# A change to a kernel

A Trainium2 kernel in raw Bass. Each change is traced through the code before it is run; then its result is given, and at the end why.

## The inputs

From the reference program:

~~~python
kernel_name = 'mk_prb_d2_jaxref_r4_de5c35'
~~~

The reference program's inputs, by name, type and shape:

~~~text
L0_attn_x: float32 [8, 512, 256]
L0_attn_Wq: float32 [256, 1024]
L0_attn_Wk: float32 [256, 1024]
L0_attn_Wv: float32 [256, 1024]
L0_attn_Wproj: float32 [1024, 256]
L0_attn_q_rms_w: float32 [64]
L0_attn_k_rms_w: float32 [64]
L0_attn_omega: float32 [16]
L0_attn_u: float32 [16, 64]
L0_ffn_gate_w: float32 [32, 256]
L0_ffn_gate_b: float32 [32]
L0_ffn_w1: float32 [32, 257, 1024]
L0_ffn_w2: float32 [32, 1025, 256]
L1_attn_W_K: float32 [256, 256]
L1_attn_W_V: float32 [256, 256]
L1_attn_W1: float32 [64, 256]
L1_attn_W2: float32 [256, 64]
L1_attn_m1: float32 [64, 256]
L1_attn_m2: float32 [256, 64]
L1_ffn_router_w: float32 [16, 256]
L1_ffn_router_b: float32 [16]
L1_ffn_w1: float32 [1024, 256]
L1_ffn_b1: float32 [1024]
L1_ffn_w2: float32 [256, 1024]
L1_ffn_b2: float32 [256]
~~~

## The kernel

This version passes the check below. Parts that the changes do not touch are left out, as marked.

~~~python
import math
from collections import namedtuple
from contextlib import ExitStack
import concourse.bass as bass
import concourse.mybir as mybir
F32 = mybir.dt.float32
F32R = mybir.dt.float32r
U32 = mybir.dt.uint32
ALU = mybir.AluOpType
ACT = mybir.ActivationFunctionType
AX = mybir.AxisListType
P = 128
# ... lines 13 to 18 left out
        self.sem = ctx.enter_context(nc.semaphore(name))
    def at(self, turn, n=None):
        n = self.per if n is None else n
        return max(turn * (self.per * self.unit) + n * self.unit, 0)
# ... lines 23 to 25 left out
        self.sem = ctx.enter_context(nc.semaphore(name))
# ... lines 27 to 42 left out
def build(nc, t, out):
    x_in = t["L0_attn_x"]
    B, T, C = x_in.shape
    NT = T // P
    KC = C // P
    H, D = t["L0_attn_u"].shape
    HP = H // 2
    E = t["L0_ffn_gate_w"].shape[0]
    F = t["L0_ffn_w1"].shape[2]
# ... lines 52 to 56 left out
    GRP = P // E
    assert (B, T, C, H, D, E, F) == (8, 512, 256, 16, 64, 32, 1024) and GRP == 4
# ... lines 59 to 64 left out
    with ExitStack() as whole:
        def sb_in(ctx):
            return lambda name, shape, dt=F32: ctx.enter_context(nc.sbuf_tensor(name, shape, dt))
# ... lines 68 to 83 left out
        g = dict(nc=nc, B=B, T=T, C=C, NT=NT, KC=KC, H=H, D=D, HP=HP, E=E, F=F, NB=NB, HC=HC, M1=M1, TOPK=TOPK, GRP=GRP,
# ... lines 85 to 90 left out
def attention_constants(g, ctx):
    KC, HP, NT, T, C, H, D = (g[k] for k in ("KC", "HP", "NT", "T", "C", "H", "D"))
# ... lines 93 to 105 left out
    tokens, early = share(
# ... lines 107 to 110 left out
    return dict(
# ... lines 112 to 118 left out
        **tokens, **early,
        qaug=sb("qaug", [P, T], F32R),
        kaug=sb("kaug", [P, T], F32R),
        ag=sb("ag", [P, NT, D + 4], F32R),
# ... lines 123 to 125 left out
    KC, C, HC, M1, NB = (g[k] for k in ("KC", "C", "HC", "M1", "NB"))
# ... lines 127 to 132 left out
def routing_tiles(g):
    NT, C, KC, E, T, H, D = (g[k] for k in ("NT", "C", "KC", "E", "T", "H", "D"))
    SLOTS = 3
    return (
# ... lines 137 to 145 left out
        ("stats", [P, SLOTS, NT, 6], F32),
        ("mv", [P, SLOTS, NT, 2], F32),
        ("var", [P, SLOTS, NT], F32),
        ("rstd", [P, SLOTS, NT], F32),
        ("shift", [P, SLOTS, NT], F32),
# ... lines 151 to 160 left out
        ("pickT", [P, NT, E], F32),
        ("raw_w", [P, KC, 3, H * D], F32),
        ("u_in", [P, H, D], F32),
        ("kw", [P, D], F32),
        ("ss", [P, H], F32),
        ("slope", [P, H], F32),
        ("om", [P, H], F32),
        ("e0", [P, H], F32),
        ("l0", [P, H], F32),
        ("gk", [P, KC, H], F32),
        ("qk_w", [P, 2], F32))
def route_tokens(nc, t, g, ctx, tiles, bank):
    B, T, C, NT, KC, E, H, D = (g[k] for k in ("B", "T", "C", "NT", "KC", "E", "H", "D"))
    ident, merged, half = g["ident"], g["merged"], g["half"]
    xnT_hi_d, xnT_lo_d, pick_d = g["xnT_hi_d"], g["xnT_lo_d"], g["pick_d"]
    w_hi, w_lo, wp_hi, wp_lo, mask, pos, omega, q_scale = (g[k] for k in (
        "w_hi", "w_lo", "wp_hi", "wp_lo", "mask", "pos", "omega", "q_scale"))
    c_hi, c_lo, qaug, kaug, ag, tok, bias2 = (g[k] for k in ("c_hi", "c_lo", "qaug", "kaug", "ag", "tok", "bias2"))
    slopes = alibi_slopes(H)
    SLOTS = 3
    gate_in, gT_hi, gT_lo, gate_b, stats, mv, var, rstd, shift, xT_hi, xT_lo = (tiles[k] for k in (
        "gate_in", "gT_hi", "gT_lo", "gate_b", "stats", "mv", "var", "rstd", "shift", "xT_hi", "xT_lo"))
    x, xn = [tiles[f"x_in{u}"] for u in range(SLOTS)], [tiles[f"xn_{u}"] for u in range(SLOTS)]
    logits, top8, left, nmax, expd, den, rden, pick, pickT = (tiles[k] for k in (
        "logits", "top8", "left", "nmax", "expd", "den", "rden", "pick", "pickT"))
    raw_w, u_in, kw, tmp, ss, slope, om, e0, l0, gk, qk_w, qaug32 = (tiles[k] for k in (
        "raw_w", "u_in", "kw", "tmp", "ss", "slope", "om", "e0", "l0", "gk", "qk_w", "qaug32"))
    bT, bL, bP, bM = (bank[2:4], bank[4:6]), bank[6], bank[7][:, 0:P], bank[7][:, P:]
    ev = lambda name, per, unit=1: Signal(ctx, nc, "r_" + name, per, unit)
    gate_load, gate_t, gate_copied = ev("gate_load", 2, 16), ev("gate_t", 1), ev("gate_copied", 2)
    load = [ev(f"load{u}", 1, 16) for u in range(SLOTS)]
    store, store_p = [ev(f"store{u}", 2, 16) for u in range(2)], [ev(f"store_p{u}", 1, 16) for u in range(2)]
    u_load, qk_load, w_load = ev("u_load", 3, 16), ev("qk_load", 4, 16), ev("w_load", 3, 16)
    stat, agg, var_done = ev("stat", NT), ev("agg", NT), ev("var_done", 1)
    rstd_done, shift_done = ev("rstd_done", 2), ev("shift_done", 1)
    xn_done, hi_done, lo_done = ev("xn_done", NT), ev("hi_done", KC), ev("lo_done", KC)
    topped, nmax_done, left_done, rden_done = ev("topped", 1), ev("nmax_done", 1), ev("left_done", 1), ev("rden_done", 1)
    kept_done, pick_done, merged_done, pickT_done = (
        ev("kept_done", 1), ev("pick_done", 1), ev("merged_done", 1), ev("pickT_done", 1))
    pe_xT, pe_gate, pe_pickT, pe_merged = ev("pe_xT", KC), ev("pe_gate", 1), ev("pe_pickT", 1), ev("pe_merged", 1)
    logits_done, exp_done, w_hi_done, w_lo_done = ev("logits_done", 1), ev("exp_done", 1), ev("w_hi_done", 1), ev("w_lo_done", 1)
    u_sq, u_ss, u_kw, u_max, e_in, e_exp, e_log = (
        ev(n, 1) for n in ("u_sq", "u_ss", "u_kw", "u_max", "e_in", "e_exp", "e_log"))
    u_rs, slopes_done, mask_set, small, gk_mul, gk_sum = (
# ... lines 205 to 210 stand in the diff
        def get(b):
            eng.dma_start(x[b % SLOTS][:, :, :], t["L0_attn_x"][b].rearrange("(n p) c -> p n c", p=P)).then_inc(load[b % SLOTS].sem, 16)
        get(0)
        eng.dma_start(gate_in[:, :], t["L0_ffn_gate_w"]).then_inc(gate_load.sem, 16)
        eng.dma_start(gate_b[:, :], t["L0_ffn_gate_b"].unsqueeze(1)).then_inc(gate_load.sem, 16)
        get(1)
        get(2)
        for dst, src in ((u_in[:, :, :], t["L0_attn_u"].partition_broadcast(P)),
                         (kw[:, :], t["L0_attn_k_rms_w"].partition_broadcast(P)),
                         (om[:, :], t["L0_attn_omega"].partition_broadcast(P))):
            eng.dma_start(dst, src).then_inc(u_load.sem, 16)
        for i, name in enumerate(("L0_attn_Wq", "L0_attn_Wk", "L0_attn_Wv")):
            eng.dma_start(raw_w[:, :, i, :], t[name].rearrange("(k p) n -> p k n", p=P)).then_inc(w_load.sem, 16)
        def put(b):
            eng.wait_ge(lo_done.sem, lo_done.at(b))
            if b >= 2:
                eng.dma_start(xnT_hi_d[b], xT_hi[:, b % 2, :, :].bitcast(F32)).then_inc(store[b % 2].sem, 16)
                eng.dma_start(xnT_lo_d[b], xT_lo[:, b % 2, :, :].bitcast(F32)).then_inc(store[b % 2].sem, 16)
        def put_pick(b):
            eng.wait_ge(pick_done.sem, pick_done.at(b))
            eng.dma_start(pick_d[b], pick[:, b % 2, :]).then_inc(store_p[b % 2].sem, 16)
        for b in range(B):
            put(b)
            if b + 3 < B:
                eng.wait_ge(xn_done.sem, xn_done.at(b))
                get(b + 3)
            if b > 0:
                put_pick(b - 1)
        put_pick(B - 1)
        for u in range(2):
            eng.wait_ge(store[u].sem, store[u].at(B // 2 - 2))
            eng.wait_ge(store_p[u].sem, store_p[u].at(B // 2 - 1))
    def tensor(eng, early):
        eng.wait_ge(gate_load.sem, gate_load.at(0))
        for k in range(KC):
            m = eng.transpose(bP[:, k * E:(k + 1) * E], gate_in[:, k * P:(k + 1) * P], ident[0:E, 0:E])
        m.then_inc(gate_t.sem, 1)
        def turn_x(b):
            eng.wait_ge(lo_done.sem, lo_done.at(b - 2))
            eng.wait_ge(xn_done.sem, xn_done.at(b))
            for k in range(KC):
                for n in range(NT):
                    m = eng.transpose(bT[b % 2][k][:, n * P:(n + 1) * P], xn[b % SLOTS][:, n, k * P:(k + 1) * P], ident[:, :])
                m.then_inc(pe_xT.sem, 1)
        def gate(b):
            x_hi, x_lo = split_of(b, c_hi, xT_hi), split_of(b, c_lo, xT_lo)
            eng.wait_ge(gate_copied.sem, gate_copied.at(0))
            eng.wait_ge(logits_done.sem, logits_done.at(b - 1))
            start = True
            for k in range(KC):
                eng.wait_ge(lo_done.sem, lo_done.at(b, k + 1))
                for w, a in ((gT_hi, x_lo), (gT_lo, x_hi), (gT_hi, x_hi)):
                    m = eng.matmul(bL[0:E, :], w[:, k, :], a[:, k, :], start=start,
                                   stop=(k == KC - 1 and w is gT_hi and a is x_hi))
                    start = False
# ... lines 266 to 282 stand in the diff
        gate(0)
        turn_x(1)
        for b in range(B):
            if b + 1 < B:
                gate(b + 1)
            early(b, 0)
            turn_pick(b)
# ... lines 290 to 297 stand in the diff
                eng.dma_start(qk_w[rows, i:i + 1], t[name].unsqueeze(1)).then_inc(qk_load.sem, 16)
        eng.preload_act_table_set("natural_log_exp_and_others")
        def norm(b):
            u = b % SLOTS
            eng.wait_ge(load[u].sem, load[u].at(b // SLOTS))
            eng.wait_ge(shift_done.sem, shift_done.at(b))
            eng.wait_ge(pe_merged.sem, pe_merged.at(b - SLOTS))
            for n in range(NT):
                eng.activation(xn[u][:, n, :], x[u][:, n, :], ACT.Identity, scale=rstd[:, u, n:n + 1],
                               bias=shift[:, u, n:n + 1]).then_inc(xn_done.sem, 1)
        def split_high(b):
            x_hi = split_of(b, c_hi, xT_hi)
            if b >= 4:
                eng.wait_ge(store[b % 2].sem, store[b % 2].at(b // 2 - 2))
                eng.wait_ge(pe_gate.sem, pe_gate.at(b - 2))
            for k in range(KC):
                eng.wait_ge(pe_xT.sem, pe_xT.at(b, k + 1))
                eng.activation(x_hi[:, k, :], bT[b % 2][k][:, :], ACT.Copy).then_inc(hi_done.sem, 1)
        def copy_logits(b):
            eng.wait_ge(gate_load.sem, gate_load.at(0))
            eng.wait_ge(pe_gate.sem, pe_gate.at(b))
            eng.wait_ge(left_done.sem, left_done.at(b - 2))
            eng.wait_ge(exp_done.sem, exp_done.at(b - 2))
            eng.activation(logits[:, b % 2, :], bL[0:E, :], ACT.Identity, bias=gate_b[:, 0:1]).then_inc(logits_done.sem, 1)
        def exp(b):
            eng.wait_ge(nmax_done.sem, nmax_done.at(b))
            eng.wait_ge(pick_done.sem, pick_done.at(b - 1))
# ... lines 325 to 337 stand in the diff
                           raw_w[:, k, i, :].rearrange("p (h n) -> p h n", n=P), ACT.Copy).then_inc(w_hi_done.sem, 1)
        norm(0)
        split_high(0)
        norm(1)
        copy_logits(0)
        for b in range(B):
# ... lines 344 to 350 stand in the diff
                norm(b + 2)
            if b < 6:
                split_weights(b // 2, b % 2)
            if b == 6:
                eng.wait_ge(e_in.sem, e_in.at(0))
                eng.activation(e0[:, :], e0[:, :], ACT.Exp).then_inc(e_exp.sem, 1)
                eng.wait_ge(e_exp.sem, e_exp.at(0))
# ... lines 358 to 365 stand in the diff
            u = b % SLOTS
            eng.wait_ge(var_done.sem, var_done.at(b))
            eng.wait_ge(xn_done.sem, xn_done.at(b - SLOTS))
            eng.tensor_tensor(rstd[:, u, :], var[:, u, :], half[:, 0:NT], ALU.pow).then_inc(rstd_done.sem, 1)
            eng.tensor_scalar(mv[:, u, :, 0], mv[:, u, :, 0], -1.0, None, ALU.mult).then_inc(rstd_done.sem, 1)
            eng.wait_ge(rstd_done.sem, rstd_done.at(b))
            eng.tensor_tensor(shift[:, u, :], mv[:, u, :, 0], rstd[:, u, :], ALU.mult).then_inc(shift_done.sem, 1)
        def split_weights(i, k):
            eng.wait_ge(w_hi_done.sem, w_hi_done.at(2 * i + k))
            eng.tensor_tensor(w_lo[:, k, :, i * P:(i + 1) * P],
                              raw_w[:, k, i, :].rearrange("p (h n) -> p h n", n=P),
                              w_hi[:, k, :, i * P:(i + 1) * P].bitcast(F32), ALU.subtract).then_inc(w_lo_done.sem, 1)
        eng.memset(mask[:, :], 0.0).then_inc(mask_set.sem, 1)
        eng.iota(pos[:, :], pattern=[[P, NT]], base=-(T // 2), channel_multiplier=1,
                 allow_small_or_imprecise_dtypes=True)
        for h in range(H):
            eng.memset(slope[:, h:h + 1], slopes[h]).then_inc(slopes_done.sem, 1)
        eng.wait_ge(mask_set.sem, mask_set.at(0))
        eng.affine_select(out=mask[:, T - P:T], in_=mask[:, T - P:T], compare_op=ALU.is_ge,
                          fill=NEG, base=0, pattern=[[-1, P]], channel_multiplier=1).then_inc(cleared.sem, 1)
        for b in range(3):
            power(b)
        eng.iota(qaug32[:, :], pattern=[[-1, T]], base=T // 2, channel_multiplier=0,
                 allow_small_or_imprecise_dtypes=True).then_inc(aug_set.sem, 1)
        for i, h in enumerate(range(0, P, D)):
            rows = qaug32[h:h + D, :]
            eng.wait_ge(aug_set.sem, aug_set.at(0, 1 + 2 * i))
            eng.affine_select(out=rows, in_=rows, compare_op=ALU.is_ge, fill=1.0, base=1, pattern=[[0, T]],
                              channel_multiplier=-1).then_inc(aug_set.sem, 1)
            eng.wait_ge(aug_set.sem, aug_set.at(0, 2 + 2 * i))
            eng.affine_select(out=rows, in_=rows, compare_op=ALU.is_ge, fill=0.0, base=3, pattern=[[0, T]],
                              channel_multiplier=-1).then_inc(aug_set.sem, 1)
        eng.wait_ge(aug_set.sem, aug_set.at(0, 5))
        for tile in (tok[:, :, :], bias2[:, :], ag[:, :, :].bitcast(F32), kaug[:, :].bitcast(F32), g["backT"][:, :]):
            eng.memset(tile, 0.0).then_inc(cleared.sem, 1)
        for b in range(B):
            if b + 3 < B:
                power(b + 3)
            if b < 6:
                split_weights(b // 2, b % 2)
            if b == 2:
                eng.wait_ge(u_max.sem, u_max.at(0))
                eng.tensor_tensor(ss[:, :], ss[:, :], half[:, 0:H], ALU.pow).then_inc(u_rs.sem, 1)
    def vector(eng, early):
        def moments(b):
            u = b % SLOTS
            eng.wait_ge(load[u].sem, load[u].at(b // SLOTS))
            eng.wait_ge(shift_done.sem, shift_done.at(b - SLOTS))
# ... lines 414 to 426 left out
        def choose(b):
            eng.wait_ge(logits_done.sem, logits_done.at(b))
# ... lines 429 to 443 left out
        def square_u():
            eng.wait_ge(u_load.sem, u_load.at(0))
            eng.tensor_tensor(tmp[:, :, :], u_in[:, :, :], u_in[:, :, :], ALU.mult).then_inc(u_sq.sem, 1)
            eng.scalar_tensor_tensor(e0[:, :], om[:, :], -1.0, om[:, :], ALU.mult, ALU.min).then_inc(e_in.sem, 1)
            eng.wait_ge(u_sq.sem, u_sq.at(0))
            eng.tensor_reduce(ss[:, :], tmp[:, :, :], AX.X, ALU.add).then_inc(u_ss.sem, 1)
        def scale_u():
            eng.tensor_tensor(u_in[:, :, :], u_in[:, :, :],
                              kw[:, :].unsqueeze(1).to_broadcast([P, H, D]), ALU.mult).then_inc(u_kw.sem, 1)
            eng.wait_ge(u_ss.sem, u_ss.at(0))
            eng.tensor_scalar(ss[:, :], ss[:, :], 1e-12, None, ALU.max).then_inc(u_max.sem, 1)
        def gate_keys(k):
            eng.wait_ge(w_load.sem, w_load.at(0))
            eng.wait_ge(u_kw.sem, u_kw.at(0))
            eng.wait_ge(gk_sum.sem, gk_sum.at(k - 1))
            eng.tensor_tensor(tmp[:, :, :], raw_w[:, k, 1, :].rearrange("p (h d) -> p h d", h=H),
                              u_in[:, :, :], ALU.mult).then_inc(gk_mul.sem, 1)
            eng.wait_ge(gk_mul.sem, gk_mul.at(k))
            eng.tensor_reduce(gk[:, k, :], tmp[:, :, :], AX.X, ALU.add).then_inc(gk_sum.sem, 1)
        def finish_gate_keys():
            eng.wait_ge(u_rs.sem, u_rs.at(0))
            for k in range(KC):
                src = gk[:, k, :].rearrange("p (h n) -> p h n", n=2)
                eng.wait_ge(gk_sum.sem, gk_sum.at(k))
                eng.scalar_tensor_tensor(gk[:, k, :], gk[:, k, :], float(D) ** -0.5, ss[:, :], ALU.mult,
                                         ALU.mult).then_inc(gk_done.sem, 1)
                eng.wait_ge(gk_done.sem, gk_done.at(k))
                eng.tensor_copy(w_hi[:, k, :, 3 * P:], src).then_inc(gk_hi.sem, 1)
                eng.wait_ge(gk_hi.sem, gk_hi.at(k))
                eng.tensor_tensor(w_lo[:, k, :, 3 * P:], src, w_hi[:, k, :, 3 * P:].bitcast(F32), ALU.subtract).then_inc(gk_split.sem, 1)
        def finish_omega():
            eng.wait_ge(e_log.sem, e_log.at(0))
            eng.scalar_tensor_tensor(om[:, :], om[:, :], 0.0, l0[:, :], ALU.max, ALU.add).then_inc(tail.sem, 1)
            eng.wait_ge(slopes_done.sem, slopes_done.at(0))
            eng.wait_ge(tail.sem, tail.at(0))
            eng.tensor_tensor(omega[:, :], om[:, :], slope[:, :], ALU.mult).then_inc(ready.sem, 1)
            eng.wait_ge(qk_load.sem, qk_load.at(0))
            eng.scalar_tensor_tensor(q_scale[:, :], qk_w[:, 0:1], float(D) ** -0.5, qk_w[:, 1:2],
                                     ALU.mult, ALU.mult).then_inc(ready.sem, 1)
            eng.wait_ge(aug_set.sem, aug_set.at(0, 5))
            eng.tensor_copy(qaug[:, :], qaug32[:, :]).then_inc(ready.sem, 1)
        moments(0)
        eng.wait_ge(gate_t.sem, gate_t.at(0))
        grid = bP[:, 0:KC * E].rearrange("p (k e) -> p k e", k=KC)
        eng.tensor_copy(gT_hi[:, :, :], grid).then_inc(gate_copied.sem, 1)
        eng.wait_ge(gate_copied.sem, gate_copied.at(0, 1))
        eng.tensor_tensor(gT_lo[:, :, :], grid, gT_hi[:, :, :].bitcast(F32), ALU.subtract).then_inc(gate_copied.sem, 1)
        moments(1)
        split_low(0)
# ... lines 493 to 502 stand in the diff
            if b == 0:
                scale_u()
            if b in (1, 2):
                gate_keys(b - 1)
            if b == 4:
                finish_gate_keys()
            if b == 6:
                finish_omega()
    def weights_ready(eng):
        eng.wait_ge(w_lo_done.sem, w_lo_done.at(5))
        eng.wait_ge(gk_split.sem, gk_split.at(KC - 1))
    def over(eng):
        eng.wait_ge(merged_done.sem, merged_done.at(B - 1))
        eng.wait_ge(w_lo_done.sem, w_lo_done.at(5))
        eng.wait_ge(ready.sem, ready.at(0))
        eng.wait_ge(cleared.sem, cleared.at(0))
        for u in range(2):
            eng.wait_ge(store[u].sem, store[u].at(B // 2 - 2))
            eng.wait_ge(store_p[u].sem, store_p[u].at(B // 2 - 1))
    return Routing(sync, tensor, scalar, gpsimd, vector, weights_ready, over)
def attend(nc, t, out, g):
    B, T, C, NT, KC, H, D, HP, E, F, GRP = (g[k] for k in (
        "B", "T", "C", "NT", "KC", "H", "D", "HP", "E", "F", "GRP"))
    merged, eo_d = g["merged"], g["eo_d"]
    FW = F // GRP
    NF = FW // P
    NTURN = B * HP
    assert E * 2 == NTURN
    HC, M1, NB = g["HC"], g["M1"], g["NB"]
    backT = g["backT"]
    ident = g["ident"]
    xnT_hi_d, xnT_lo_d, x1_d = g["xnT_hi_d"], g["xnT_lo_d"], g["x1_d"]
    w_hi, w_lo, wp_hi, wp_lo, mask, pos, omega, q_scale, W = (g[k] for k in (
        "w_hi", "w_lo", "wp_hi", "wp_lo", "mask", "pos", "omega", "q_scale", "W"))
    xT_hi, xT_lo, qaug, kaug, ag, tok, bias2 = (g[k] for k in ("c_hi", "c_lo", "qaug", "kaug", "ag", "tok", "bias2"))
    off = [P * c * (c + 1) // 2 for c in range(NT + 1)]
    offT = [0, 512, 896, 1152, 1280]
    segT = ((0, 512), (512, 896), (896, 1280))
    AG = D + 4
    with ExitStack() as ctx:
        sb = g["sb_in"](ctx)
        area_raw = sb("area_raw", [P, 2 * NT * W])
        raw = area_raw[:, :].rearrange("p (u n w) -> p u n w", u=2, n=NT)
        area_sq = sb("area_sq", [P, NT * 2 * P])
# ... lines 547 to 557 left out
        routed, scores, hidden, early = share(
# ... lines 559 to 571 left out
        proj_in = early["proj_in"]
# ... lines 573 to 585 left out
        bank = g["banks"](ctx, 8, "at")
        bQ, bR, bS = bank[0:2], bank[2:5], bank[5:8]
        bY, bX, bH = bS
        bP = (bS, [bR[2], bR[0], bR[1]])
        bC = bS + [bR[2], bR[0], bR[1]]
        route = route_tokens(nc, t, g, ctx, dict(
            routed, gate_in=hidT[0:E, :, :].rearrange("p f q -> p (f q)"), tmp=xr[:, :, :].rearrange("p n (h d) -> p (n h) d", d=D),
# ... lines 593 to 632 left out
        at = KC * (C + M1)
# ... lines 634 to 659 left out
        with nc.Block() as block:
# ... lines 661 to 734 left out
            def _(eng):
                def project(j, n):
                    if n == 0:
                        eng.wait_ge(xT_load[(j // HP) % 2].sem, xT_load[(j // HP) % 2].at(j // HP // 2 - 1))
                        eng.wait_ge(raw_A.sem, raw_A.at(j - 1, 2))
                    elif n == 1:
                        eng.wait_ge(raw_A.sem, raw_A.at(j - 1, 3))
                    elif n == 2:
                        eng.wait_ge(raw_D.sem, raw_D.at(j))
                    else:
                        eng.wait_ge(raw_A.sem, raw_A.at(j, 1))
                    start = True
                    for k in range(KC):
                        for a, w in ((xT_lo, w_hi), (xT_hi, w_lo), (xT_hi, w_hi)):
                            m = eng.matmul(bQ[n % 2][:, 0:W], a[:, (j // HP) % 2, k, n * P:(n + 1) * P], w[:, k, j % HP, :],
                                           start=start, stop=(k == KC - 1 and a is xT_hi and w is w_hi))
                            start = False
                    m.then_inc(pe_q.sem, 1)
                def scores(s, c):
                    for q, k, ready in ((qT_hi, kT_hi, k_hi_done), (qT_lo, kT_hi, q_lo_done), (qT_hi, kT_lo, k_lo_done),
# ... lines 755 to 757 left out
                        for h in range(2):
                            i, at = place[c, h]
                            rows = slice(h * D, (h + 1) * D)
# ... lines 761 to 789 left out
                def turn_p(s, h, i):
                    chunks, pe_p = ((0,), (1,), (2, 3))[i], (pe_p0, pe_p1)[h]
                    at = 0
                    for kc in chunks:
                        for c in range(kc, NT):
                            m = eng.transpose(bP[h][i][:, at:at + P],
# ... lines 796 to 810 left out
                def values(s):
# ... lines 812 to 816 left out
                    for kc in range(NT):
                        for j in range(GRP):
                            rows = slice(j * E, (j + 1) * E)
                            m = eng.matmul(bY[rows, kc * P:T], v[:, s % 2, kc, rows], probT[j * E // D][:, offT[kc]:offT[kc + 1]],
# ... lines 821 to 843 left out
                        for j in range(GRP):
                            p = eng.matmul(bX[j * E:(j + 1) * E, 0:C], hidT[:, f, j * E:(j + 1) * E],
                                           w2[:, j * NF + f, :], start=(f == 0), stop=(f == NF - 1))
                    p.then_inc(pe_eo.sem, 1)
                def output(b, n):
                    if n == 0:
                        eng.wait_ge(wp_lo_done.sem, wp_lo_done.at(1))
                        eng.wait_ge(y_done.sem, y_done.at(b * HP + HP - 1))
                    if n >= 2:
                        eng.wait_ge(o_done.sem, o_done.at(b, n - 1))
                    elif b < B - 1:
                        eng.wait_ge(raw_A.sem, raw_A.at(b * HP + HP + 2, n + 2))
                    else:
                        eng.wait_ge(prep_done.sem, prep_done.at(len(jobs) - 2))
                    for h in range(HP):
                        for y, w in ((yT_lo, wp_hi), (yT_hi, wp_lo), (yT_hi, wp_hi)):
                            m = eng.matmul(bQ[n % 2][:, 0:C], y[:, h, n * P:(n + 1) * P], w[:, h, :],
                                           start=(h == 0 and y is yT_lo), stop=(h == HP - 1 and y is yT_hi and w is wp_hi))
                    m.then_inc(pe_o.sem, 1)
                def prepare(s, slot):
                    for n in jobs_at.get((s, slot), ()):
                        dst, width, srcs = jobs[n]
                        if n == 0:
                            eng.wait_ge(g["l1_load"], 3 * 16)
                            eng.wait_ge(w1n_load.sem, w1n_load.at(0))
                            eng.wait_ge(raw_A.sem, raw_A.at(NTURN - 1))
                        if n == 4:
                            eng.wait_ge(w2n_load.sem, w2n_load.at(0))
                        if n == 8:
                            eng.wait_ge(small_load.sem, small_load.at(0))
                        if srcs is None:
                            eng.wait_ge(prep_done.sem, prep_done.at(n - 1))
                        eng.wait_ge(prep_done.sem, prep_done.at(n - 2))
                        if srcs is None:
                            eng.wait_ge(pt1_A.sem, pt1_A.at(NTURN - 1))
                            for k in range(KC):
                                for kk in range(KC):
                                    m = eng.matmul(bR[2][:, k * M1:(k + 1) * M1], wk[:, kk, k * P:(k + 1) * P],
                                                   m1T[:, kk, :], start=(kk == 0), stop=(kk == KC - 1))
                        else:
                            for i, src in enumerate(srcs):
                                rows, cols = src.shape
                                m = eng.transpose(bQ[n % 2][0:cols, i * width:(i + 1) * width], src, ident[0:rows, 0:rows])
                        m.then_inc(pe_prep.sem, 1)
                def early(b, i):
# ... lines 889 to 903 stand in the diff
                project(1, 2)
                project(1, 3)
                route.over(eng)
                for s in range(NTURN + 1):
                    if s < NTURN:
                        all_scores(s)
                    else:
                        eng.wait_ge(y_done.sem, y_done.at(s - 2))
                        eng.wait_ge(eo_done.sem, eo_done.at(E - 1))
                    if s > 0:
                        turn_p0(s - 1)
                    if s + 2 < NTURN:
                        eng.wait_ge(o_done.sem, o_done.at((s - 1) // HP - 1))
                        project(s + 2, 0)
                    prepare(s, 0)
                    if s + 2 < NTURN:
                        project(s + 2, 1)
                    prepare(s, 1)
                    if s > 0:
                        turn_p1(s - 1)
                    if ends_in(s) is not None:
                        turn_hidden(ends_in(s), s)
                    if s + 2 < NTURN:
                        project(s + 2, 2)
                    prepare(s, 2)
                    if s > 0:
                        values(s - 1)
                    if begins_in(s) is not None:
                        hidden(begins_in(s), s)
                    if ends_in(s) is not None:
                        expert_output(ends_in(s), s)
                    if s + 1 < NTURN:
                        if s == 0:
                            eng.wait_ge(maxed.sem, maxed.at(0, 8))
                        turn_q(s + 1)
                        turn_k(s + 1)
                        turn_aug(s + 1)
                    if s + 2 < NTURN:
                        project(s + 2, 3)
                    prepare(s, 3)
                    if 0 < s < NTURN and s % HP == 0:
                        for n in range(NT):
                            output(s // HP - 1, n)
                second.tensor(eng, lambda n: output(B - 1, n))
            @block.scalar
            def _(eng):
                def take_raw(j, n):
                    eng.wait_ge(pe_q.sem, pe_q.at(j, n + 1))
                    if n == 1:
                        eng.wait_ge(v_done.sem, v_done.at(j - 2))
                        eng.wait_ge(norm_done.sem, norm_done.at(j - 2))
                        eng.wait_ge(gate_in.sem, gate_in.at(j - 2))
                    eng.activation(raw[:, j % 2, n, :], bQ[n % 2][:, 0:W], ACT.Copy).then_inc(raw_A.sem, 1)
# ... lines 957 to 962 left out
                def rsqrt(j):
                    eng.wait_ge(ssd.sem, ssd.at(j))
                    eng.activation(lnv[:, :], ss[:, :], ACT.Ln).then_inc(r0_done.sem, 1)
                    eng.wait_ge(newton.sem, newton.at(j - 1))
                    eng.wait_ge(r0_done.sem, r0_done.at(j, 1))
                    eng.activation(r0[:, :], lnv[:, :], ACT.Exp, scale=-0.5).then_inc(r0_done.sem, 1)
                def gate(j):
                    eng.wait_ge(gate_in.sem, gate_in.at(j))
                    eng.wait_ge(gate_g.sem, gate_g.at(j - 1))
                    eng.activation(ge[:, :, :], ge[:, :, :], ACT.Exp).then_inc(gate_exp.sem, 1)
                    eng.wait_ge(gate_exp.sem, gate_exp.at(j, 1))
                    eng.activation(gp[:, :, :], ge[:, :, :], ACT.Ln, bias=1.0).then_inc(gate_exp.sem, 1)
                def copy_q(j):
                    eng.wait_ge(pe_s.sem, pe_s.at(j - 1))
                    eng.wait_ge(pe_t.sem, pe_t.at(j, 1))
                    eng.activation(qT_hi[:, :], bR[0][:, :], ACT.Copy, scale=q_scale[:, 0:1]).then_inc(q_hi_done.sem, 1)
                def copy_k(j):
                    eng.wait_ge(pe_t.sem, pe_t.at(j, 2))
                    eng.activation(kT_hi[:, :], bR[1][:, :], ACT.Copy).then_inc(k_hi_done.sem, 1)
                def copy_aug(j):
                    eng.wait_ge(pe_t.sem, pe_t.at(j, 3))
                    eng.activation(kaug[0:AG, :], bR[2][0:AG, :], ACT.Copy).then_inc(kaug_done.sem, 1)
                def exps(s, c):
                    if c == NT - 1:
                        eng.wait_ge(rec_done.sem, rec_done.at(s - 1))
                    for h in range(2):
                        i = order.index((c, h))
                        eng.wait_ge(maxed.sem, maxed.at(s, i + 1))
                        sl = prob[s % 2][h][:, off[c]:off[c + 1]]
                        eng.activation(sl, sl, ACT.Exp, scale=-1.0, bias=low[:, i:i + 1],
                                       accum_out=den[:, i:i + 1]).then_inc(exp_done.sem, 1)
                def copy_p(s, h, i):
                    pe_p, done = (pe_p0, pe_p1)[h], (pt0_A, pt1_A)[h]
                    if h == 0 and i == 0:
                        eng.wait_ge(pe_y.sem, pe_y.at(s - 1))
                    eng.wait_ge(pe_p.sem, pe_p.at(s, i + 1))
                    x, y = segT[i]
                    eng.activation(probT[h][:, x:y], bP[h][i][:, 0:y - x], ACT.Copy).then_inc(done.sem, 1)
                def copy_y(s):
                    eng.wait_ge(pe_o.sem, pe_o.at(s // HP - 1))
                    eng.wait_ge(pe_y.sem, pe_y.at(s))
                    eng.activation(yT_hi[:, s % HP, :], bY[:, :], ACT.Copy).then_inc(y_hi_done.sem, 1)
                def gelu(pair):
                    eng.wait_ge(biased.sem, biased.at(2 * pair + 1))
                    eng.activation(hid[:, :, :], hid[:, :, :], ACT.Gelu).then_inc(hid_done.sem, 1)
                    eng.preload_act_table_set("natural_log_exp_and_others")
                def prepare(s, slot):
                    for n in jobs_at.get((s, slot), ()):
                        if n in wide:
# ... lines 1012 to 1026 stand in the diff
                copy_k(0)
                copy_aug(0)
                take_raw(1, 2)
                take_raw(1, 3)
                for s in range(NTURN + 1):
                    if s + 1 < NTURN:
                        square(s + 1)
                    if s % 4 == 2:
                        gelu(s // 4)
                    elif s < NTURN:
                        exps(s, 3)
                        exps(s, 1)
                    if s > 0:
                        copy_p(s - 1, 0, 0)
                        copy_p(s - 1, 0, 2)
                    prepare(s, 0)
                    if s + 1 < NTURN:
                        rsqrt(s + 1)
                    if s + 2 < NTURN:
                        take_raw(s + 2, 1)
                    prepare(s, 1)
                    if s > 0:
                        copy_p(s - 1, 1, 0)
                        copy_p(s - 1, 1, 2)
                    if s % 4 == 2:
                        exps(s, 3)
                        gate(s + 1)
                        exps(s, 1)
                    if s < NTURN:
                        exps(s, 2)
                    if s + 1 < NTURN and s % 4 != 2:
                        gate(s + 1)
                    if s + 2 < NTURN:
                        take_raw(s + 2, 2)
                    prepare(s, 2)
                    if s < NTURN:
                        exps(s, 0)
                    if s > 0:
                        copy_y(s - 1)
                    if s in (1, 2):
                        part = slice((s - 1) * HP // 2, s * HP // 2)
                        eng.wait_ge(wp_load.sem, wp_load.at(0))
                        eng.activation(wp_hi[:, part, :], proj_in[:, part, :], ACT.Copy).then_inc(wp_hi_done.sem, 1)
                    if s + 1 < NTURN:
                        copy_q(s + 1)
                        copy_k(s + 1)
                        copy_aug(s + 1)
                    if s + 2 < NTURN:
                        take_raw(s + 2, 3)
# ... lines 1076 to 1078 left out
            def _(eng):
                def take_raw(j):
                    eng.wait_ge(pe_q.sem, pe_q.at(j, 1))
                    eng.wait_ge(v_done.sem, v_done.at(j - 2))
                    eng.wait_ge(squared.sem, squared.at(j - 2))
                    eng.tensor_copy(raw[:, j % 2, 0, :], bQ[0][:, 0:W]).then_inc(raw_D.sem, 1)
                def mean_square(j):
                    eng.wait_ge(squared.sem, squared.at(j))
                    eng.tensor_reduce(ss[:, :], sq[:, :, :].rearrange("p n (i d) -> p (n i) d", d=D), AX.X,
                                      ALU.add).then_inc(ssd.sem, 1)
                    eng.wait_ge(ssd.sem, ssd.at(j, 1))
                    eng.tensor_scalar(ss[:, :], ss[:, :], 1.0 / D, EPS, ALU.mult, ALU.add).then_inc(ssd.sem, 1)
# ... lines 1091 to 1106 left out
                def gate(j):
                    eng.wait_ge(gate_exp.sem, gate_exp.at(j))
                    eng.scalar_tensor_tensor(gl[:, :, :], gl[:, :, :], 0.0, gp[:, :, :], ALU.max, ALU.add).then_inc(gate_g.sem, 1)
                def norm(j):
                    eng.wait_ge(pe_t.sem, pe_t.at(j - 1, 2))
                    eng.tensor_tensor(
                        qkn[:, :, :].rearrange("p n (i d) -> p n i d", d=D),
                        raw[:, j % 2, :, 0:2 * P].rearrange("p n (i d) -> p n i d", d=D),
                        rs[:, :, :].unsqueeze(3).to_broadcast([P, NT, 4, D]), ALU.mult).then_inc(norm_done.sem, 1)
# ... lines 1116 to 1145 left out
                def copy_p(s, h):
# ... lines 1147 to 1151 left out
                    eng.tensor_copy(probT[h][:, x:y], bP[h][1][:, 0:y - x]).then_inc(done.sem, 1)
# ... lines 1153 to 1189 left out
                def early(b, i):
                    if b == B - 1:
                        take_raw(0)
                route.vector(eng, early)
# ... lines 1194 to 1197 left out
                gate(0)
                take_raw(1)
# ... lines 1200 to 1202 left out
                for s in range(NTURN + 1):
# ... lines 1204 to 1211 left out
                    if s + 2 < NTURN:
                        take_raw(s + 2)
# ... lines 1214 to 1223 left out
                    if s + 1 < NTURN:
                        gate_input(s + 1)
                        norm(s + 1)
                        gate(s + 1)
# ... lines 1228 to 1247 left out
            def _(eng):
                def augment(j):
# ... lines 1250 to 1258 left out
                    eng.tensor_copy(ag[:, :, 0:AG:D], slope32[:, :, :]).then_inc(aug_done.sem, 1)
                    eng.wait_ge(aug_done.sem, aug_done.at(j, 3))
                    eng.tensor_tensor(ag[:, :, 1:AG:D], slope32[:, :, :], ag[:, :, 0:AG:D].bitcast(F32),
                                      ALU.subtract).then_inc(aug_done.sem, 1)
                    eng.tensor_copy(ag[:, :, 2:AG:D], shift32[:, :, :]).then_inc(aug_done.sem, 1)
                    eng.wait_ge(aug_done.sem, aug_done.at(j, 5))
                    eng.tensor_tensor(ag[:, :, 3:AG:D], shift32[:, :, :], ag[:, :, 2:AG:D].bitcast(F32),
# ... lines 1266 to 1304 left out
def second_layer(nc, t, out, g):
    B, T, C, NT, KC, E, NB, HC, M1, TOPK, GRP, F = (g[k] for k in (
        "B", "T", "C", "NT", "KC", "E", "NB", "HC", "M1", "TOPK", "GRP", "F"))
# ... lines 1308 to 1314 left out
    N = NT * C
# ... lines 1316 to 1323 left out
    xn = area[:, 0:N].rearrange("p (n c) -> p n c", n=NT)
# ... lines 1325 to 1328 left out
    at = 0
# ... lines 1330 to 1377 left out
    def tensor(eng, output):
# ... lines 1379 to 1387 left out
        def turn_x(b):
            eng.wait_ge(xn_done.sem, xn_done.at(b))
            eng.wait_ge(x1_done.sem, x1_done.at(b))
            for k in range(KC):
                for n in range(NT):
                    m = eng.transpose(bF[k][:, n * P:(n + 1) * P], xn[:, n, k * P:(k + 1) * P], ident[:, :])
# ... lines 1394 to 1477 left out
    def scalar(eng):
        def copy_x(b):
# ... lines 1480 to 1482 left out
            for k in range(KC):
                eng.wait_ge(pe_xT.sem, pe_xT.at(b, k + 1))
                eng.activation(xT[:, k, :], bF[k][:, :], ACT.Copy).then_inc(xT_done.sem, xT_done.unit)
# ... lines 1486 to 1516 left out
    def vector(eng, output):
        def norm(b):
# ... lines 1519 to 1535 left out
            for n in range(NT):
                eng.tensor_scalar(xn[:, n, :], x1[:, b % 2, n, :], mv[:, n, 0:1],
# ... lines 1538 to 1629 left out
~~~

## The check

Each version is built for the chip and then run in the instruction-level simulator with its race detector on. The run must end, and the outputs must be finite and agree with the reference within bounds. A version can fail by a data race, a semaphore race, a deadlock, NaN or inf, wrong values, a read of memory that it has not written, or a refusal by the build. The simulator fills memory that was never written with NaN and refuses most reads of bytes that still belong to an earlier tile. The race detector takes semaphore waits and drains, with what follows from them, as order. Queue order serves between TensorE's matmuls and transposes, except in the row-tile case below; on another engine it does not order a compute instruction's write after an earlier compute instruction's read, whatever the distance. It also counts as data races, when nothing orders them, two engines on one PSUM bank and 32-partition quadrant, reads included; two matmuls from different row tiles of one tiling mode into one bank and quadrant; and two Pool instructions in which different Q7 cores both read or both write the same 16 partitions, the cores being counted from each operand's start partition. A wait on an engine's compute instruction covers its earlier compute instructions. Most reads of SBUF or PSUM bytes last written under another tensor's name are refused, padding included.

## Change 1, to the kernel above

~~~diff
--- before.py
+++ after.py
@@ -205,6 +205,10 @@
         ev("u_rs", 1), ev("slopes_done", H), ev("mask_set", 1), ev("small", 5), ev("gk_mul", 1), ev("gk_sum", 1))
     gk_done, gk_hi, aug_set, tail = ev("gk_done", 1), ev("gk_hi", 1), ev("aug_set", 6), ev("tail", 1)
     gk_split, ready, cleared = ev("gk_split", 1), ev("ready", 3), ev("cleared", 6)
+    def pickT_of(b):
+        return tmp[:, 0:NT * E // D, :].rearrange("p h d -> p (h d)").rearrange("p (n e) -> p n e", n=NT) if b == B - 1 else pickT
+    def bank_of(b):
+        return bL if b == B - 1 else bM
     def split_of(b, tile, ring):
         return tile[:, b, :, :] if b < 2 else ring[:, b % 2, :, :]
     def sync(eng):
@@ -266,17 +270,21 @@
             m.then_inc(pe_gate.sem, 1)
         def turn_pick(b):
             eng.wait_ge(pick_done.sem, pick_done.at(b))
-            eng.wait_ge(merged_done.sem, merged_done.at(b - 1))
+            eng.wait_ge(merged_done.sem, merged_done.at(b - 1 if b < B - 1 else b - 2))
             eng.wait_ge(pickT_done.sem, pickT_done.at(b - 1))
             for n in range(NT):
                 m = eng.transpose(bP[:, n * E:(n + 1) * E], pick[:, b % 2, n * P:(n + 1) * P], ident[0:E, 0:E])
             m.then_inc(pe_pickT.sem, 1)
         def merge(b):
-            eng.wait_ge(pickT_done.sem, pickT_done.at(b))
-            eng.wait_ge(merged_done.sem, merged_done.at(b - 1))
+            if b < B - 2:
+                eng.wait_ge(pickT_done.sem, pickT_done.at(b))
+                eng.wait_ge(merged_done.sem, merged_done.at(b - 1))
+            else:
+                eng.wait_ge(pickT_done.sem, pickT_done.at(B - 1))
+                eng.wait_ge(logits_done.sem, logits_done.at(B - 1))
             for k in range(KC):
                 for n in range(NT):
-                    m = eng.matmul(bM[:, k * E:(k + 1) * E], xn[b % SLOTS][:, n, k * P:(k + 1) * P], pickT[:, n, :],
+                    m = eng.matmul(bank_of(b)[:, k * E:(k + 1) * E], xn[b % SLOTS][:, n, k * P:(k + 1) * P], pickT_of(b)[:, n, :],
                                    start=(n == 0), stop=(n == NT - 1))
             m.then_inc(pe_merged.sem, 1)
         turn_x(0)
@@ -290,8 +298,9 @@
             early(b, 1)
             if b + 2 < B:
                 turn_x(b + 2)
-            merge(b)
-            early(b, 2)
+                merge(b)
+        merge(B - 2)
+        merge(B - 1)
     def scalar(eng, early):
         for rows in (slice(0, D), slice(D, P)):
             for i, name in enumerate(("L0_attn_q_rms_w", "L0_attn_k_rms_w")):
@@ -325,13 +334,16 @@
             eng.activation(expd[:, :], logits[:, b % 2, :], ACT.Exp, bias=nmax[:, 0:1],
                            accum_out=den[:, 0:1]).then_inc(exp_done.sem, 1)
         def copy_pick(b):
-            eng.wait_ge(pe_merged.sem, pe_merged.at(b - 1))
+            if b < B - 1:
+                eng.wait_ge(pe_merged.sem, pe_merged.at(b - 1))
+            else:
+                eng.wait_ge(gk_sum.sem, gk_sum.at(KC - 1))
             eng.wait_ge(pe_pickT.sem, pe_pickT.at(b))
-            eng.activation(pickT[:, :, :], bP[:, 0:NT * E].rearrange("p (n e) -> p n e", n=NT), ACT.Copy).then_inc(pickT_done.sem, 1)
+            eng.activation(pickT_of(b)[:, :, :], bP[:, 0:NT * E].rearrange("p (n e) -> p n e", n=NT), ACT.Copy).then_inc(pickT_done.sem, 1)
         def copy_merged(b):
             eng.wait_ge(pe_merged.sem, pe_merged.at(b))
             eng.activation(merged[:, :, :, b],
-                           bM[:, 0:KC * E].rearrange("p (k e) -> p k e", k=KC), ACT.Copy).then_inc(merged_done.sem, 1)
+                           bank_of(b)[:, 0:KC * E].rearrange("p (k e) -> p k e", k=KC), ACT.Copy).then_inc(merged_done.sem, 1)
         def split_weights(i, k):
             eng.wait_ge(w_load.sem, w_load.at(0))
             eng.activation(w_hi[:, k, :, i * P:(i + 1) * P],
@@ -344,7 +356,7 @@
             if b + 1 < B:
                 split_high(b + 1)
             exp(b)
-            if b > 0:
+            if 0 < b < B - 1:
                 copy_merged(b - 1)
             early(b, 0)
             if b + 2 < B:
@@ -358,8 +370,11 @@
                 eng.activation(l0[:, :], e0[:, :], ACT.Ln, bias=1.0).then_inc(e_log.sem, 1)
             if b + 1 < B:
                 copy_logits(b + 1)
+            early(b, 1)
             copy_pick(b)
-            early(b, 1)
+        early(B - 1, 2)
+        copy_merged(B - 2)
+        early(B - 1, 3)
         copy_merged(B - 1)
     def gpsimd(eng):
         def power(b):
@@ -493,10 +508,10 @@
         moments(2)
         square_u()
         for b in range(B):
+            early(b, 0)
             choose(b)
             if b + 1 < B:
                 split_low(b + 1)
-            early(b, 0)
             weigh(b)
             if b + 3 < B:
                 moments(b + 3)
@@ -889,15 +904,14 @@
                     if (b, i) == (B - 2, 0):
                         route.weights_ready(eng)
                         project(0, 0)
+                        project(0, 1)
                     if (b, i) == (B - 2, 1):
-                        project(0, 1)
-                    if (b, i) == (B - 2, 2):
                         project(0, 2)
+                        project(0, 3)
                     if (b, i) == (B - 1, 1):
-                        project(0, 3)
+                        project(1, 0)
+                        project(1, 1)
                 route.tensor(eng, early)
-                project(1, 0)
-                project(1, 1)
                 turn_q(0)
                 turn_k(0)
                 turn_aug(0)
@@ -1012,15 +1026,17 @@
                             eng.wait_ge(pe_prep.sem, pe_prep.at(n))
                             eng.activation(jobs[n][0][0], filled(n), ACT.Copy).then_inc(prep_hi.sem, 1)
                 def early(b, i):
+                    if (b, i) == (B - 2, 1):
+                        take_raw(0, 1)
                     if (b, i) == (B - 1, 0):
-                        take_raw(0, 1)
                         take_raw(0, 2)
-                    if (b, i) == (B - 1, 1):
                         take_raw(0, 3)
                         square(0)
+                    if (b, i) == (B - 1, 2):
+                        rsqrt(0)
+                    if (b, i) == (B - 1, 3):
+                        gate(0)
                 route.scalar(eng, early)
-                rsqrt(0)
-                gate(0)
                 take_raw(1, 1)
                 route.over(eng)
                 copy_q(0)
~~~

### Trace

1. The hunks in order.
- New `pickT_of` puts turn 7's transposed pick in `tmp[:, 0:2, :]`; new `bank_of` sends turn 7's merge to `bL` (bank 6).
- PE: `turn_pick(7)` waits `merged_done.at(5)`; `merge(6)` and `merge(7)` move after the loop and wait `pickT_done.at(7)` and `logits_done.at(7)`.
- PE `early(b, 2)` goes.
- Scalar: `copy_pick(7)` waits `gk_sum` instead of `pe_merged.at(6)`; `copy_merged` reads `bank_of(b)`; `copy_merged(6)` leaves the loop; `early(b, 1)` precedes `copy_pick(b)`; `early(7, 2)` and `early(7, 3)` are new.
- Vector: `early(b, 0)` goes before `choose(b)`.
- `project(0, 1..3)`, `project(1, 0..1)`, scalar `take_raw(0, 1)`, `rsqrt(0)` and `gate(0)` move earlier.

2. Shapes. `NT * E // D` is 4*32/64 = 2, so the view of `tmp` is 2*64 = 128 columns, regrouped as [P, 4, 32], the shape of `pickT`. It is contiguous, in SBUF, and legal as ACT output and PE moving operand. `bank_of(7)` gives `bL[:, k*32:(k+1)*32]`, 64 fp32 columns of a 512-column bank. The merge starts each k group after the previous one has ended, so a `start` that clears bits over the bank harms no open group, the zero-region rule of the Trainium skill's PSUM page.

3. Who writes `tmp` before the read? `copy_pick(7)` writes all 128 columns; `merge(7)` waits `pickT_done.at(B - 1)` = 8. The older users of `tmp` are on vector: `square_u` and `gate_keys(0)`, `gate_keys(1)`. The last reader increments `gk_sum`, and `gk_sum.at(KC - 1)` = 2 is waited on before the write. `tmp` is a view of `xr`, one name for both ends.
Could `xr` be loaded by an early DMA before `merge(7)` ends? The code that loads `xr` is in left-out lines. That stays open; nothing printed shows a conflict.

4. Is `pickT` of turn 6 still intact for the late `merge(6)`? `copy_pick(7)` now writes `tmp`, so turn 6's `pickT` is not overwritten. The removed `pe_merged.at(6)` wait protected `pickT`. `xn` slots are 6 % 3 = 0 and 7 % 3 = 1; the last `norm` is `norm(7)`, and both are read-only afterwards.

5. Bank 7. `turn_pick(7)` writes `bP` while `copy_merged(5)` may still read `bM`? `merged_done.at(5)` = 6 closes that, and `pickT_done.at(6)` closes the reader of `bP`. `merge(6)` writes `bM` in bank 7: `copy_pick(7)` reads `bP` in the same bank, and `pickT_done.at(7)` orders it first. `merge(6)` dropped `merged_done.at(5)`, but `turn_pick(7)` on the same queue already waited for it. `copy_merged(6)` waits `pe_merged.at(6)` = 7; meanwhile `merge(7)` writes only bank 6.

6. Bank 6. The last reader of `bL` is `copy_logits(7)`; `logits_done.at(7)` = 8 is waited on before `merge(7)`. `gate(7)` is an earlier PE instruction. The next users of bank 6 are the scores in `bS`; PE passes `route.over(eng)` first, which waits `merged_done.at(B - 1)` = 8, the copy out of `bL`. `turn_q(0)`, `turn_k(0)` and `turn_aug(0)` before it go to `bR`, banks 2 to 4, by the copies that read them.

7. Run turns 0, 3 and 5 by hand. PE turn 0: `gate(1)`, `turn_pick(0)`, `turn_x(2)`, `merge(0)` waiting `pickT_done` 1. Turn 3 has the same order with `merged_done` 3. At turn 5, `merge(5)` waits `pickT_done` 6 and `merged_done` 5, and scalar supplies the latter in `copy_merged(4)` of its turn 5. `copy_pick(6)` waits `pe_merged.at(5)` = 6, met.

8. Turn 6, deadlock question. PE: `gate(7)`, then `weights_ready`, `project(0, 0)`, `project(0, 1)`; their `raw_A` targets are at turn -1, zero or less. `w_lo_done` and `gk_split` come from turns up to 5 and 4. Scalar: `exp(6)`, `copy_merged(5)`, `copy_logits(7)`, `take_raw(0, 1)` needing `pe_q` 2, already issued ahead of `turn_pick(6)`. Then `copy_pick(6)`.
PE `turn_pick(6)` needs `pick_done` 7 from `weigh(6)`, which rests on `exp(6)`. Then `project(0, 2)` waits `raw_D.at(0)`.
Vector reaches `take_raw(0)` at the head of turn 7, after `finish_omega`, whose `e_log` is scalar work before `copy_logits(7)`. No cycle. `project(0, 3)` waits the `raw_A` of `take_raw(0, 1)`, reached.

9. Turn 7. Vector `take_raw(0)` needs `pe_q` 1 and precedes `choose(7)`. Scalar runs `exp(7)`, then `take_raw(0, 2)`, `take_raw(0, 3)` on `pe_q` 3 and 4, produced without needing `exp(7)`. `square(0)` and `copy_pick(7)` follow. PE: `turn_pick(7)`, then `project(1, 0)` on `raw_A.at(0, 2)` and `project(1, 1)` on `raw_A.at(0, 3)`, both ahead of `copy_pick(7)` in the scalar queue. Each `bQ` bank is drained by the wait before its reuse: bank 0 by `raw_D` then `raw_A` 2, bank 1 by `raw_A` 1 then 3.

10. The tail. Scalar `rsqrt(0)` waits `ssd.at(0)`: vector's `mean_square(0)` follows `route.vector`, and its `squared` comes from `square(0)`. Then `copy_merged(6)`, `gate(0)` on `gate_in.at(0)`, `copy_merged(7)`. If vector had `route.over` before its `gate_input(0)`, it would wait for `copy_merged(7)` behind `gate(0)`: a deadlock. Lines 1194 to 1197 are left out, so the place of `over` there is not shown. The printed `gate(0)` and `take_raw(1)` follow them, and scalar's own order puts `over` after `take_raw(1, 1)`; no printed line makes the cycle. Vector's `gate(0)` needs scalar's `gate_exp`, issued without waiting on vector's.

11. `rsqrt(0)` and the vector work it releases now overlap `merge(6)` and `merge(7)`, where `copy_merged(7)` used to come first. Do `lnv`, `r0`, `ge`, `gp` or `qkn` share bytes with `xn` or `pickT`? The `share` lists are left out. These writes were already ahead of scalar's `route.over`, which suggests storage outside the shared part but does not prove it.

12. Weighing. The printed lines show every removed wait replaced by another or by a new buffer or bank, and a complete order through turns 6 and 7. The riskiest new access is `merge(7)` writing bank 6 and reading `tmp`, closed by `logits_done.at(B - 1)` and `pickT_done.at(B - 1)`. The remaining doubts are left-out aliasing (a race) and the place of vector's `over` (a deadlock). The forecast is a pass.

Verdict before the run: it passes the check (chance of passing: 71 in 100).

### Result

The version passed the check. It also gave the right result on a Trainium2 chip.

## Why change 1 passed

A near version failed with a data race:

~~~text
PsumBankConflict: PSUM bank conflict (core 0): Activation READ(at7) and the earlier PE WRITE(at7) both use PSUM bank 7, partitions 0-31, and nothing orders them: the earlier instruction is PE instruction #244 and engine Activation is only synchronized with PE instructions through #238.
Prior Instruction I-1084 :  PE Matmult out=[dt.float32@at7_set+224:[[512, 128], [1, 32]]] in=[dt.float32@pickT_set+32:[[128, 128], [1, 32]], dt.float32@xn_1_set+384:[[1024, 128], [1, 128]]] start_tensor_calc=False stop_tensor_calc=False tile_size=(128, 128) tile_position=(0, 0) 
[cut]
~~~

From that version to this one:

~~~diff
--- before.py
+++ after.py
@@ -206,4 +206,8 @@
     gk_done, gk_hi, aug_set, tail = ev("gk_done", 1), ev("gk_hi", 1), ev("aug_set", 6), ev("tail", 1)
     gk_split, ready, cleared = ev("gk_split", 1), ev("ready", 3), ev("cleared", 6)
+    def pickT_of(b):
+        return tmp[:, 0:NT * E // D, :].rearrange("p h d -> p (h d)").rearrange("p (n e) -> p n e", n=NT) if b == B - 1 else pickT
+    def bank_of(b):
+        return bL if b == B - 1 else bM
     def split_of(b, tile, ring):
         return tile[:, b, :, :] if b < 2 else ring[:, b % 2, :, :]
@@ -273,9 +277,13 @@
             m.then_inc(pe_pickT.sem, 1)
         def merge(b):
-            eng.wait_ge(pickT_done.sem, pickT_done.at(b))
-            eng.wait_ge(merged_done.sem, merged_done.at(b - 1 if b < B - 1 else b - 2))
+            if b < B - 2:
+                eng.wait_ge(pickT_done.sem, pickT_done.at(b))
+                eng.wait_ge(merged_done.sem, merged_done.at(b - 1))
+            else:
+                eng.wait_ge(pickT_done.sem, pickT_done.at(B - 1))
+                eng.wait_ge(logits_done.sem, logits_done.at(B - 1))
             for k in range(KC):
                 for n in range(NT):
-                    m = eng.matmul(bM[:, (b % 2 * KC + k) * E:(b % 2 * KC + k + 1) * E], xn[b % SLOTS][:, n, k * P:(k + 1) * P], pickT[:, n, :],
+                    m = eng.matmul(bank_of(b)[:, k * E:(k + 1) * E], xn[b % SLOTS][:, n, k * P:(k + 1) * P], pickT_of(b)[:, n, :],
                                    start=(n == 0), stop=(n == NT - 1))
             m.then_inc(pe_merged.sem, 1)
@@ -327,11 +335,14 @@
                            accum_out=den[:, 0:1]).then_inc(exp_done.sem, 1)
         def copy_pick(b):
-            eng.wait_ge(pe_merged.sem, pe_merged.at(b - 1))
+            if b < B - 1:
+                eng.wait_ge(pe_merged.sem, pe_merged.at(b - 1))
+            else:
+                eng.wait_ge(gk_sum.sem, gk_sum.at(KC - 1))
             eng.wait_ge(pe_pickT.sem, pe_pickT.at(b))
-            eng.activation(pickT[:, :, :], bP[:, 0:NT * E].rearrange("p (n e) -> p n e", n=NT), ACT.Copy).then_inc(pickT_done.sem, 1)
+            eng.activation(pickT_of(b)[:, :, :], bP[:, 0:NT * E].rearrange("p (n e) -> p n e", n=NT), ACT.Copy).then_inc(pickT_done.sem, 1)
         def copy_merged(b):
             eng.wait_ge(pe_merged.sem, pe_merged.at(b))
             eng.activation(merged[:, :, :, b],
-                           bM[:, b % 2 * KC * E:(b % 2 + 1) * KC * E].rearrange("p (k e) -> p k e", k=KC), ACT.Copy).then_inc(merged_done.sem, 1)
+                           bank_of(b)[:, 0:KC * E].rearrange("p (k e) -> p k e", k=KC), ACT.Copy).then_inc(merged_done.sem, 1)
         def split_weights(i, k):
             eng.wait_ge(w_load.sem, w_load.at(0))
~~~

The weak place is `merge(7)`, issued on PE right behind `merge(6)` with no wait for `copy_merged(6)`. `copy_merged(6)` waits `pe_merged.at(6)` = 7, which covers PE only through the end of `merge(6)`, so it can read `bM` while `merge(7)` is writing. The line that keeps this right is `return bL if b == B - 1 else bM`: `merge(7)` writes bank 6, freed by its wait on `logits_done.at(B - 1)` = 8, while the read stays in bank 7.

The near version kept both merges in `bM`, at disjoint columns by `b % 2`, with `merge(7)` waiting `pickT_done.at(7)` and, of the copies out of `bM`, only `merged_done.at(5)`. The printed write, PE #244, is at7+224 = 128 + 96 with `xn_1` and `pickT`, which is `merge(7)` at k = 1, n = 1, its sixth matmul. Activation was synchronized through #238, just before that merge's first. The reading instruction is cut off; likely it is `copy_merged(6)`.

The deciding rule stands in the message and on the Trainium skill's PSUM page: two engines on one bank and quadrant need an order, disjoint columns or not. Before the change, `merged_done.at(b - 1)` in `merge` gave it.

`pickT_of` matches this: `copy_pick(7)` no longer overwrites the `pickT` that the late `merge(6)` reads, and `gk_sum.at(KC - 1)` = 2 frees `tmp`.

The trace in hindsight. Steps 5 and 6 decided it: `copy_merged(6)` waits for 7 while `merge(7)` writes only bank 6, and bank 6 is free at `logits_done` 8. Step 4 closed the other half, turn 6's `pickT`. Among the places that rested on left-out lines were the load of `xr` in step 3, the calls of `mean_square(0)` and of vector's `over` in step 10, and the `share` lists in step 11. The passing run settles that no deadlock arises and that the checker finds no race or foreign read through that aliasing.

To carry over. When a change lets a PE write run ahead of another engine's copy out of PSUM, check that the two use different banks (or quadrants), not merely different columns, and that the new bank's last reader is waited for.
